# Distance-biased grouped-query attention with a low-rank expert gate and residual

A Trainium2 kernel in raw Bass, and a series of changes to it. Each change is traced through the code, then its result is given.

The kernel normalizes `x`, projects it per head group to queries, keys and values, and runs a softmax with a distance bias over the key blocks of each query block, eight groups by eight blocks. Matrix products run on the tensor engine as three products of a high and a low part, split by ScalarE on one side and by VectorE or GpSimd on the other. The probabilities of every block but the last group's last are transposed in 32x32 squares by VectorE into `squared`, carried between partition quadrants by DMA into `moved`, a view of `x_sb`, and split into `pt_hi` and `pt_lo`. Each engine runs its own program, a prologue and then a software pipeline of slots over blocks. Counting semaphores, many of whose expected values the `counter` functions compute per group and block, order the engines' work.

## The inputs

The reference program's inputs, by name, type and shape:

~~~text
L0_attn_x: float32 [2, 512, 512]
L0_attn_Wq: float32 [4096, 512]
L0_attn_Wk: float32 [1024, 512]
L0_attn_Wv: float32 [1024, 512]
L0_attn_Wo: float32 [512, 4096]
L0_attn_q_norm_w: float32 [128]
L0_attn_k_norm_w: float32 [128]
L0_ffn_A: float32 [8, 16, 512]
L0_ffn_B: float32 [8, 512, 16]
L0_ffn_Wr: float32 [8, 512]
L0_ffn_br: float32 [8]
~~~

## The kernel

This version passes the check below. Parts that the changes do not touch are left out, as marked.

~~~python
from contextlib import ExitStack
import numpy as np
import concourse.bass as bass
from concourse import mybir
F32 = mybir.dt.float32
F32R = mybir.dt.float32r
ALU = mybir.AluOpType
ACT = mybir.ActivationFunctionType
AX = mybir.AxisListType
P = 128
BATCH, SEQ, DM = 2, 512, 512
HEADS, GROUPS, HD = 32, 8, 128
HPG = HEADS // GROUPS
QB = SEQ // P
BLOCKS = BATCH * QB
UNITS = GROUPS * BLOCKS
KC = DM // P
QW = HPG * HD
NORMED = HPG + 1
QK = NORMED * HD
QKV = QK + HD
EXPERTS, RANK = 8, 16
LOW = EXPERTS * RANK
AW = 256
FFN_SCALE = 2.0 * EXPERTS
LN_EPS, RMS_EPS = 1e-5, 1e-6
MASKED = 1e30
HUGE = 3e38
WARMING = 21
BY_PE = BLOCKS - 1
TURNS = (QB - 1, *range(QB - 1))
SILU_SLOT = 4
REST_SLOT = 6
FINISH = {5: (0, 1), 6: (2, 3), 7: (4,), 8: (5,)}
QUAD = 32
QUADS = P // QUAD
LO_BY_DVE = (2, 3)
C_IDENT = 0
C_DIST = C_IDENT + P
C_SLOPE = C_DIST + SEQ
C_FACTOR = C_SLOPE + HEADS
C_END = C_FACTOR + GROUPS * NORMED
def constants():
# ... lines 44 to 54 left out
    return c
def counter(per_unit):
    n = len(per_unit)
    def value(g, t, e):
        return g * sum(per_unit) + (t // n) * sum(per_unit) + sum(per_unit[:t % n]) + e
    return value
ONE = counter([1] * BLOCKS)
TWO = counter([2] * BLOCKS)
PER_HEAD = counter([HPG] * BLOCKS)
PER_KEY_BLOCK = counter([i + 1 for i in range(QB)] * BATCH)
PER_BATCH = counter(([1] + [0] * (QB - 1)) * BATCH)
LO_POOL = counter([1, 2, 3, QB - len(LO_BY_DVE)] * BATCH)
LO_DVE = counter([0, 0, 0, len(LO_BY_DVE)] * BATCH)
MOVED = counter([16 * QUADS * QUADS] * BLOCKS)
K_AND_Q_LO = counter(([1] + [2] * (QB - 1)) * BATCH)
def keys_of(t):
    return t % QB + 1
def build(nc, x, wqkv, wo, aw, bt, br, qkw, consts, y):
    with ExitStack() as ctx:
        def sb(name, shape, dt=F32):
            return ctx.enter_context(nc.sbuf_tensor(name, [P, *shape], dt))
        def psum(name, shape):
            return ctx.enter_context(nc.psum_tensor(name, [P, *shape], F32))
        def sem(name):
            return ctx.enter_context(nc.semaphore(name))
# ... lines 80 to 91 left out
        q_full = sb("q_full", [QW])
        k_full = sb("k_full", [P])
        q_hi, q_lo = (sb(f"q_{p}", [QW], F32R) for p in ("hi", "lo"))
        k_hi, k_lo = (sb(f"k_{p}", [BATCH, SEQ], F32R) for p in ("hi", "lo"))
        v_hi, v_lo = (sb(f"v_{p}", [BATCH, QB, HD], F32R) for p in ("hi", "lo"))
        probs = sb("probs", [HPG, SEQ])
        squared = sb("squared", [QUADS, QB * HPG * QUAD])
        moved = [x_sb[:, n * QB:(n + 1) * QB, :] for n in range(2)]
        pt_hi, pt_lo = (sb(f"pt_{p}", [QB, HPG * P], F32R) for p in ("hi", "lo"))
        bt_hi, bt_lo = pt_hi[:, QB - 1, :], pt_lo[:, QB - 1, :]
        o_hi, o_lo = (sb(f"o_{p}", [HPG, P], F32R) for p in ("hi", "lo"))
        acc = sb("acc", [BLOCKS, DM])
        gate = sb("gate", [BLOCKS, DM])
        slope = sb("slope", [HPG])
# ... lines 106 to 118 left out
        logits = sb("logits", [2, EXPERTS])
        logit_max = sb("logit_max", [2])
        route = sb("route", [2, EXPERTS])
        route_sum = sb("route_sum", [2])
        route_inv = sb("route_inv", [2])
        low = probs[:, 0:2, 2 * P:4 * P].rearrange("p a (s l) -> p a s l", s=2)
        aw_raw = squared[:, :, 0:LOW + EXPERTS]
        aw_hi = wo_hi[:, 2:HPG, :].rearrange("p a (b n) -> p (a b) n", b=2)
        aw_lo = wo_lo[:, 2:HPG, :].rearrange("p a (b n) -> p (a b) n", b=2)
        lt_hi = pt_hi[:, 2, :].rearrange("p (a s n) -> p a s n", a=2, s=2)
        lt_lo = pt_lo[:, 2, :].rearrange("p (a s n) -> p a s n", a=2, s=2)
        bt_raw = gate[:, BLOCKS - 1, :]
        x_late = [w_raw[:, :, :].rearrange("p c n -> p (c n)")[:, m * DM:(m + 1) * DM] for m in range(BLOCKS - 2)]
# ... lines 132 to 173 left out
        low_turned = sem("low_turned")
        lt_hi_done = sem("lt_hi_done")
        lt_lo_done = sem("lt_lo_done")
        gate_in_done = sem("gate_in_done")
        gate_in_kept = sem("gate_in_kept")
        gate_done = sem("gate_done")
        w_hi_done = sem("w_hi_done")
        w_lo_done = sem("w_lo_done")
        wo_hi_done = sem("wo_hi_done")
        wo_lo_done = sem("wo_lo_done")
        slope_set = sem("slope_set")
        factor_set = sem("factor_set")
        qkv_ready = sem("qkv_ready")
# ... lines 187 to 199 left out
        scores_taken = sem("scores_taken")
        biased_ready = sem("biased_ready")
        exp_ready = sem("exp_ready")
        recip_ready = sem("recip_ready")
        probs_ready = sem("probs_ready")
        probs_squared = sem("probs_squared")
        probs_moved = sem("probs_moved")
        probs_turned = sem("probs_turned")
        pt_hi_ready = sem("pt_hi_ready")
        pt_lo_by_pool = sem("pt_lo_by_pool")
        pt_lo_by_dve = sem("pt_lo_by_dve")
        mix_ready = sem("mix_ready")
        o_hi_ready = sem("o_hi_ready")
# ... lines 213 to 221 left out
        def pipeline(eng, slot):
            with eng.Fori(0, GROUPS - 1) as g:
                for t in range(3, BLOCKS + 3):
                    slot(g, t, GROUPS)
            for t in range(3, BLOCKS + 3):
                slot(GROUPS - 1, t, 1)
        def here(t, left):
            return 0 <= t < BLOCKS * left
        def by_pe(t, left):
            return left == 1 and t == BY_PE
        def moved_block(t, j):
            return moved[t % 2][:, :, j * P:(j + 1) * P]
        def by_quad(part, j):
            return part[:, j, :].rearrange("p (a n) -> p a n", a=QUADS)
        def mixed(u, left):
            return mixed_by_head if by_pe(u, left) else mixed_by_quad
        def o_part(part, u, left):
            by_head = part[:, :, :]
            return by_head if by_pe(u, left) else by_head.rearrange("p h (a n) -> p h a n", a=QUADS)
        def out_bank(u, left):
            return qkv_ps[:, 0, :] if left == 1 and u == BLOCKS - 2 else out_ps[:, :]
        block = ctx.enter_context(nc.Block())
        @block.sync
        def _(sp):
            def load_x(t):
                sp.dma_start(x_sb[:, t, :], x[t * P:(t + 1) * P, :]).then_inc(x_loaded[t], 16)
            def load_w(c):
                sp.dma_start(w_raw[:, c, :], wqkv[0:1, :, c * QKV:(c + 1) * QKV].rearrange("a p n -> p (a n)")).then_inc(w_first[c], 16)
            load_x(0)
            load_w(0)
            sp.dma_start(ident, consts[:, C_IDENT:C_DIST]).then_inc(ident_loaded, 16)
            load_x(1)
            for c in range(1, KC):
                load_w(c)
            load_x(2)
            sp.dma_start(aw_raw, aw.rearrange("p (c n) -> p c n", c=KC)).then_inc(ffn_loaded, 16)
            sp.dma_start(cst[:, C_DIST:C_END], consts[:, C_DIST:C_END]).then_inc(small_loaded, 16)
            sp.dma_start(br_sb[:, :], br).then_inc(small_loaded, 16)
            sp.dma_start(qkw_sb[:, :], qkw).then_inc(small_loaded, 16)
            for t in range(3, 6):
                load_x(t)
            sp.dma_start(bt_raw, bt).then_inc(bt_loaded, 16)
            for t in range(6, BLOCKS):
                load_x(t)
            sp.dma_start(wo_raw[:, :, :].rearrange("p c n -> p (c n)"), wo[0:1].rearrange("a p n -> p (a n)")).then_inc(wo_loaded, 16)
            def move_probs(g, t):
                i, to = t % QB, moved[t % 2]
                sp.wait_ge(probs_squared, TWO(g, t, 2))
                for k in range(QUADS):
                    for q in range(QUADS):
                        sp.dma_start(to[k * QUAD:(k + 1) * QUAD, q, 0:(i + 1) * P],
                                     squared[q * QUAD:(q + 1) * QUAD, k, 0:(i + 1) * P]).then_inc(probs_moved, 16)
            def next_w(g, chunks):
                sp.wait_ge(w_lo_done, g * KC + KC)
                for c in chunks:
                    sp.dma_start(w_raw[:, c, :], wqkv[bass.ds(g + 1, 1), :, c * QKV:(c + 1) * QKV].rearrange("a p n -> p (a n)")).then_inc(w_loaded, 16)
            def next_wo(g, half):
                sp.wait_ge(wo_lo_done, g * HPG + HPG)
                sp.dma_start(wo_raw[:, 2 * half:2 * half + 2, :].rearrange("p c n -> p (c n)"),
                             wo[bass.ds(g + 1, 1), :, 2 * half * DM:2 * (half + 1) * DM].rearrange("a p n -> p (a n)")).then_inc(wo_loaded, 16)
            def slot(g, t, left):
                if here(t, left) and not by_pe(t, left):
                    move_probs(g, t)
                if left > 1 and t in (3, 4):
                    next_w(g, range(2 * (t - 3), 2 * (t - 3) + 2))
                if left > 1 and t in (6, 7):
                    next_wo(g, t - 6)
                if left == 1 and t == 3:
                    sp.wait_ge(w_lo_done, GROUPS * KC)
                    sp.dma_start(w_raw[:, :, :].rearrange("p c n -> p (c n)").rearrange("p (t n) -> p t n", n=DM),
                                 x[0:(BLOCKS - 2) * P, :].rearrange("(t p) n -> p t n", p=P)).then_inc(x_again, 16)
                if left == 1 and t == 5:
                    sp.wait_ge(wo_lo_done, GROUPS * HPG)
                    sp.dma_start(wo_raw[:, 0:2, :], x[(BLOCKS - 2) * P:BLOCKS * P, :].rearrange("(t p) n -> p t n", p=P)).then_inc(x_again, 16)
            sp.wait_ge(xt_turned, BLOCKS)
            for t in range(3):
                move_probs(0, t)
# ... lines 299 to 309 left out
        def _(pool):
            nc.gpsimd.memset(minus_half[:, :], -0.5).then_inc(half_set, 1)
            nc.gpsimd.memset(acc[:, :, :], 0.0).then_inc(acc_ready, 1)
            pool.wait_ge(half_set, 1)
            def inverse_std(t):
                pool.wait_ge(var_done, t + 1)
                nc.gpsimd.tensor_tensor(rstd[:, t:t + 1], var_eps[:, t:t + 1], minus_half[:, 0:1], ALU.pow).then_inc(rstd_done, 1)
            def split_w(group, chunks=range(KC)):
                for c in chunks:
                    pool.wait_ge(w_hi_done, group * KC + (c + 1))
                    nc.gpsimd.tensor_tensor(w_lo[:, c, :], w_raw[:, c, :], w_hi[:, c, :].bitcast(F32),
                                            ALU.subtract).then_inc(w_lo_done, 1)
            def split_wo(group, heads):
                for h in heads:
                    pool.wait_ge(wo_hi_done, group * HPG + (h + 1))
                    nc.gpsimd.tensor_tensor(wo_lo[:, h, :], wo_raw[:, h, :], wo_hi[:, h, :].bitcast(F32),
                                            ALU.subtract).then_inc(wo_lo_done, 1)
            def inverse_rms(g, u):
                pool.wait_ge(mean_sq_ready, ONE(g, u, 1))
                nc.gpsimd.tensor_tensor(inv_rms[:, :], mean_sq[:, :], minus_half[:, 0:NORMED],
                                        ALU.pow).then_inc(inv_rms_ready, 1)
            def turned_lo(g, t):
                for j in range(t % QB + 1):
                    if t % QB < QB - 1 or j not in LO_BY_DVE:
                        pool.wait_ge(pt_hi_ready, PER_KEY_BLOCK(g, t, j + 1))
                        nc.gpsimd.tensor_tensor(by_quad(pt_lo, j), moved_block(t, j), by_quad(pt_hi, j).bitcast(F32),
                                                ALU.subtract).then_inc(pt_lo_by_pool, 1)
            def finish_y(m):
                if m == 0:
                    pool.wait_ge(gate_done, 1)
                    pool.wait_ge(x_again, 32)
                pool.wait_ge(acc_ready, 1 + ONE(GROUPS - 1, m, 1))
                nc.gpsimd.tensor_tensor(acc[:, m, :], acc[:, m, :], gate[:, m, :], ALU.mult).then_inc(gated_ready, 1)
                pool.wait_ge(gated_ready, m + 1)
                nc.gpsimd.tensor_tensor(acc[:, m, :], acc[:, m, :], x_late[m], ALU.add).then_inc(y_ready, 1)
            def start_last_y():
                for k, m in enumerate((BLOCKS - 2, BLOCKS - 1)):
                    nc.gpsimd.tensor_tensor(acc[:, m, :], acc[:, m, :], gate[:, m, :], ALU.mult).then_inc(rest_gated, 1)
                    pool.wait_ge(rest_gated, k + 1)
                    nc.gpsimd.tensor_tensor(x_late[m], x_late[m], acc[:, m, :], ALU.add).then_inc(rest_ready, 1)
            def slot(g, t, left):
                w_due = t % BLOCKS in (5, 6) and here(t - t % BLOCKS + BLOCKS, left)
                if w_due and t % BLOCKS == 6:
                    split_w(g + 1, range(1, KC))
                if t % BLOCKS == 2 and here(t, left) and t > 2:
                    split_wo(g + t // BLOCKS, range(0, HPG))
                if here(t - 1, left) and not by_pe(t - 1, left):
                    turned_lo(g, t - 1)
                if w_due and t % BLOCKS == 5:
                    split_w(g + 1, range(0, 1))
                if here(t + 2, left):
                    inverse_rms(g, t + 2)
                if left == 1:
                    for m in FINISH.get(t, ()):
                        finish_y(m)
                    if t == REST_SLOT:
                        start_last_y()
            inverse_std(0)
# ... lines 368 to 372 left out
                inverse_std(t)
            inverse_rms(0, 1)
            for t in range(6, BLOCKS):
                inverse_std(t)
            split_wo(0, range(0, 2))
            inverse_rms(0, 2)
            inverse_rms(0, 3)
            split_wo(0, range(2, HPG))
            turned_lo(0, 0)
            slot(0, 2, GROUPS)
            pipeline(pool, slot)
        @block.scalar
        def _(act):
            def split_w(group, chunks):
                if 0 in chunks:
                    act.wait_ge(w_loaded, group * 16 * KC)
                for c in chunks:
                    nc.scalar.activation(w_hi[:, c, :], w_raw[:, c, :], ACT.Copy).then_inc(w_hi_done, 1)
            def split_first_w(chunks):
                for c in chunks:
                    act.wait_ge(w_first[c], 16)
                    nc.scalar.activation(w_hi[:, c, :], w_raw[:, c, :], ACT.Copy).then_inc(w_hi_done, 1)
            def split_wo(group, heads):
                act.wait_ge(wo_loaded, group * 32 + 16)
                for h in heads:
                    nc.scalar.activation(wo_hi[:, h, :], wo_raw[:, h, :], ACT.Copy).then_inc(wo_hi_done, 1)
            def turned_x_hi(t):
                act.wait_ge(xt_turned, t + 1)
                nc.scalar.activation(xt_hi[:, :, t * P:(t + 1) * P],
                                     turn_ps[:, t % 2, :].rearrange("p (c n) -> p c n", c=KC),
                                     ACT.Copy).then_inc(xt_hi_done, 1)
            def route_exp(p):
                act.wait_ge(logits_done, 2 * p + 2)
                for b in range(2):
                    nc.scalar.activation(route[:, b, :], logits[:, b, :], ACT.Exp, bias=logit_max[:, b:b + 1], scale=-1.0,
                                         accum_out=route_sum[:, b:b + 1]).then_inc(route_done, 1)
            def turned_low_hi(p):
                act.wait_ge(low_turned, p + 1)
                nc.scalar.activation(lt_hi[:, p % 2, :, :], lt_ps[p], ACT.Copy).then_inc(lt_hi_done, 1)
            def keep_gate_in(t):
                act.wait_ge(gate_in_done, t + 1)
                nc.scalar.activation(gate[:, t, :], gate_ps[t][:, :], ACT.Copy, scale=FFN_SCALE).then_inc(gate_in_kept, 1)
            def gates():
                nc.scalar.activation(gate[:, :, :], gate[:, :, :], ACT.Silu).then_inc(gate_done, 1)
            def exponentials(g, t, heads):
                n = keys_of(t) * P
                for h in heads:
                    act.wait_ge(biased_ready, PER_HEAD(g, t, h + 1))
                    nc.scalar.activation(probs[:, h, 0:n], probs[:, h, 0:n], ACT.Exp, bias=neg_max[:, h:h + 1],
                                         scale=-1.0, accum_out=total[:, h:h + 1]).then_inc(exp_ready, 1)
            def normalize_probs(g, t, heads):
                n = keys_of(t) * P
                act.wait_ge(recip_ready, TWO(g, t, heads[0] // 2 + 1))
                for h in heads:
                    nc.scalar.activation(probs[:, h, 0:n], probs[:, h, 0:n], ACT.Copy,
                                         scale=recip[:, h:h + 1]).then_inc(probs_ready, 1)
            def mixed_hi(g, u, left):
                act.wait_ge(mix_ready, ONE(g, u, 1))
                nc.scalar.activation(o_part(o_hi, u, left), mixed(u, left), ACT.Copy).then_inc(o_hi_ready, 1)
            def turned_qk_hi(g, u):
                b, ui = u // QB % BATCH, u % QB
                q_ps, k_ps = turn_ps[:, 0, :], turn_ps[:, 1, 0:P]
                act.wait_ge(qk_turned, TWO(g, u, 1))
                nc.scalar.activation(q_hi[:, :] if ui > 0 else q_full[:, :], q_ps, ACT.Copy, scale=qkw_sb[:, 0:1]).then_inc(qk_hi_ready, 1)
                act.wait_ge(qk_turned, TWO(g, u, 2))
                if ui == 0:
                    nc.scalar.activation(k_full[:, :], k_ps, ACT.Copy, scale=qkw_sb[:, 1:2]).then_inc(k_full_ready, 1)
                nc.scalar.activation(k_hi[:, b, ui * P:(ui + 1) * P], k_ps, ACT.Copy, scale=qkw_sb[:, 1:2]).then_inc(qk_hi_ready, 1)
            def square_qk(g, u):
                act.wait_ge(qkv_ready, ONE(g, u, 1))
                nc.scalar.activation(squares[:, :, :].rearrange("p h d -> p (h d)"), qkv_flat[:, 0:QK],
                                     ACT.Square).then_inc(squares_ready, 1)
            def value_hi(g, u):
                nc.scalar.activation(v_hi[:, u // QB % BATCH, u % QB, :], v_ps, ACT.Copy).then_inc(v_hi_ready, 1)
            def moved_hi(g, t):
                act.wait_ge(probs_moved, MOVED(g, t, 16 * QUADS * QUADS))
                if t > 0:
                    act.wait_ge(mix_ready, ONE(g, t, 0))
                for j in range(t % QB + 1):
                    nc.scalar.activation(by_quad(pt_hi, j), moved_block(t, j), ACT.Copy).then_inc(pt_hi_ready, 1)
            def turned_hi(n):
                act.wait_ge(probs_turned, n + 1)
                nc.scalar.activation(pt_hi[:, TURNS[n], :], turn_ps[:, n % 2, :], ACT.Copy).then_inc(pt_hi_ready, 1)
            def slot(g, t, left):
                w_due = t % BLOCKS in (5, 6) and here(t - t % BLOCKS + BLOCKS, left)
                wo_due = t % BLOCKS == 2 and here(t, left) and t > 2
                if here(t, left):
                    exponentials(g, t, range(0, 2))
                if w_due and t % BLOCKS == 6:
                    split_w(g + 1, range(1, 2))
                if here(t, left):
                    normalize_probs(g, t, range(0, 2))
                    exponentials(g, t, range(2, HPG))
                if w_due and t % BLOCKS == 6:
                    split_w(g + 1, range(2, 3))
                if wo_due:
                    act.wait_ge(out_ready, ONE(g, t - 2, 0))
                    split_wo(g + t // BLOCKS, range(0, 2))
                if here(t - 2, left) and not by_pe(t - 2, left):
                    mixed_hi(g, t - 2, left)
                if here(t, left):
                    normalize_probs(g, t, range(2, HPG))
                if w_due and t % BLOCKS == 6:
                    split_w(g + 1, range(3, KC))
                if wo_due:
                    split_wo(g + t // BLOCKS, range(2, HPG))
                if here(t + 1, left):
                    turned_qk_hi(g, t + 1)
                if here(t - 1, left) and not by_pe(t - 1, left):
                    moved_hi(g, t - 1)
                if here(t + 2, left):
                    square_qk(g, t + 2)
                    value_hi(g, t + 2)
                if w_due and t % BLOCKS == 5:
                    split_w(g + 1, range(0, 1))
                if left == 1:
                    if t == SILU_SLOT:
                        gates()
                    if t == BLOCKS:
                        for n in range(QB):
                            turned_hi(n)
                        mixed_hi(g, BLOCKS - 1, left)
# ... lines 495 to 497 left out
            turned_x_hi(1)
            act.wait_ge(ffn_loaded, 16)
            act.wait_ge(aw_zeroed, 3)
            nc.scalar.activation(aw_hi[:, :, 0:LOW + EXPERTS], aw_raw[:, :, :], ACT.Copy).then_inc(ffn_hi_done, 1)
            square_qk(0, 0)
            value_hi(0, 0)
            act.wait_ge(bt_loaded, 16)
            nc.scalar.activation(bt_hi, bt_raw, ACT.Copy).then_inc(ffn_hi_done, 1)
            route_exp(0)
            turned_x_hi(2)
# ... lines 508 to 534 left out
            exponentials(0, 1, range(2, HPG))
            normalize_probs(0, 1, range(0, 2))
            turned_qk_hi(0, 2)
            normalize_probs(0, 1, range(2, HPG))
            turned_low_hi(2)
            split_wo(0, range(2, HPG))
            square_qk(0, 3)
            value_hi(0, 3)
            keep_gate_in(4)
            turned_low_hi(3)
            keep_gate_in(5)
            keep_gate_in(6)
            keep_gate_in(7)
            moved_hi(0, 0)
# ... lines 549 to 551 left out
        def _(dve):
# ... lines 553 to 555 left out
            def moments_of(t):
                dve.wait_ge(x_loaded[t], 16)
                nc.vector.bn_stats(bn[:, t, :], x_sb[:, t, :]).then_inc(bn_done, 1)
                dve.wait_ge(bn_done, t + 1)
                nc.vector.bn_aggr(moments[:, t, :], bn[:, t, :]).then_inc(moments_done, 1)
                dve.wait_ge(moments_done, t + 1)
                nc.vector.tensor_scalar(var_eps[:, t:t + 1], moments[:, t, 1:2], LN_EPS, None, ALU.add).then_inc(var_done, 1)
            def normalize_x(t):
                dve.wait_ge(rstd_done, t + 1)
                nc.vector.tensor_scalar(x_sb[:, t, :], x_sb[:, t, :], moments[:, t, 0:1], rstd[:, t:t + 1],
                                        ALU.subtract, ALU.mult).then_inc(xn_done, 1)
            def split_first_w(c):
                dve.wait_ge(w_hi_done, c + 1)
                dve.wait_ge(w_lo_done, c)
                nc.vector.tensor_tensor(w_lo[:, c, :], w_raw[:, c, :], w_hi[:, c, :].bitcast(F32),
                                        ALU.subtract).then_inc(w_lo_done, 1)
            def turned_x_lo(t):
                dve.wait_ge(xt_hi_done, t + 1)
                nc.vector.tensor_tensor(xt_lo[:, :, t * P:(t + 1) * P],
                                        turn_ps[:, t % 2, :].rearrange("p (c n) -> p c n", c=KC),
                                        xt_hi[:, :, t * P:(t + 1) * P].bitcast(F32), ALU.subtract).then_inc(xt_lo_done, 1)
            def router_logits(p):
                dve.wait_ge(low_done, p + 1)
                for b in range(2):
                    nc.vector.tensor_tensor_reduce(logits[:, b, :], low_ps[p % 2][:, b, LOW:LOW + EXPERTS], br_sb[:, :],
                                                   -1.0, HUGE, ALU.add, ALU.min, logit_max[:, b:b + 1]).then_inc(logits_done, 1)
            def scale_low(p):
                dve.wait_ge(route_done, 2 * p + 2)
                nc.vector.reciprocal(route_inv[:, :], route_sum[:, :]).then_inc(route_inv_done, 1)
                dve.wait_ge(route_inv_done, p + 1)
                for b in range(2):
                    nc.vector.scalar_tensor_tensor(
                        out=low[:, p % 2, b, :].rearrange("p (e r) -> p e r", e=EXPERTS),
                        in0=low_ps[p % 2][:, b, 0:LOW].rearrange("p (e r) -> p e r", e=EXPERTS), scalar=route_inv[:, b:b + 1],
                        in1=route[:, b, :].unsqueeze(2).broadcast_to([P, EXPERTS, RANK]),
                        op0=ALU.mult, op1=ALU.mult).then_inc(low_scaled, 1)
            def turned_low_lo(p):
                dve.wait_ge(lt_hi_done, p + 1)
                nc.vector.tensor_tensor(lt_lo[:, p % 2, :, :], lt_ps[p], lt_hi[:, p % 2, :, :].bitcast(F32),
                                        ALU.subtract).then_inc(lt_lo_done, 1)
            def set_slope(g, t):
                if t > 0:
                    dve.wait_ge(biased_ready, PER_HEAD(g, t, 0))
                col = (g + t // BLOCKS) * HPG
                nc.vector.tensor_copy(slope[:, :], cst[:, bass.ds(col + C_SLOPE, HPG)]).then_inc(slope_set, 1)
                dve.wait_ge(slope_set, g + (t // BLOCKS + 1))
            def set_factor(g, u):
                if u > 0:
                    dve.wait_ge(inv_ready, ONE(g, u, 0))
                col = (g + u // BLOCKS) * NORMED
                nc.vector.tensor_copy(factor[:, :], cst[:, bass.ds(col + C_FACTOR, NORMED)]).then_inc(factor_set, 1)
            def bias(g, t, h):
                n = keys_of(t) * P
                dve.wait_ge(scores_ready, PER_HEAD(g, t, h + 1))
                dve.sem_inc(scores_taken, 1)
                nc.vector.tensor_tensor_reduce(
                    probs[:, h, 0:n], score_ps[:, h % 2, 0:n], cst[:, C_DIST + SEQ - n:C_DIST + SEQ],
                    slope[:, h:h + 1], HUGE, ALU.add, ALU.min, neg_max[:, h:h + 1]).then_inc(biased_ready, 1)
            def reciprocals(g, t, h):
                dve.wait_ge(exp_ready, PER_HEAD(g, t, h + 2))
                nc.vector.reciprocal(recip[:, h:h + 2], total[:, h:h + 2]).then_inc(recip_ready, 1)
            def square_probs(g, t, h):
                n = keys_of(t) * P
                dve.wait_ge(probs_ready, PER_HEAD(g, t, h + 2))
                if t > 0 and h == 0:
                    dve.wait_ge(probs_moved, MOVED(g, t, 0))
                if t >= 2 and h == 2:
                    dve.wait_ge(pt_lo_by_pool, LO_POOL(g, t - 1, 0))
                blocks = squared[:, :, :].rearrange("p k (j h n) -> p h j k n", j=QB, h=HPG)
                nc.vector.transpose(blocks[:, h:h + 2, 0:keys_of(t), :, :],
                                    probs[:, h:h + 2, 0:n].rearrange("p h (j k n) -> p h j k n", k=QUADS, n=QUAD)).then_inc(probs_squared, 1)
            def turned_qk_lo(g, u):
                b, ui = u // QB % BATCH, u % QB
                ks = slice(ui * P, (ui + 1) * P)
                q_ps, k_ps = turn_ps[:, 0, :], turn_ps[:, 1, 0:P]
                if ui > 0:
                    dve.wait_ge(qk_hi_ready, TWO(g, u, 1))
                    nc.vector.scalar_tensor_tensor(out=q_lo[:, :], in0=q_ps, scalar=qkw_sb[:, 0:1], in1=q_hi[:, :].bitcast(F32),
                                                   op0=ALU.mult, op1=ALU.subtract).then_inc(qk_lo_ready, 1)
                dve.wait_ge(qk_hi_ready, TWO(g, u, 2))
                nc.vector.scalar_tensor_tensor(out=k_lo[:, b, ks], in0=k_ps, scalar=qkw_sb[:, 1:2], in1=k_hi[:, b, ks].bitcast(F32),
                                               op0=ALU.mult, op1=ALU.subtract).then_inc(qk_lo_ready, 1)
            def mixed_lo(g, u, left):
                dve.wait_ge(o_hi_ready, ONE(g, u, 1))
                nc.vector.tensor_tensor(o_part(o_lo, u, left), mixed(u, left), o_part(o_hi, u, left).bitcast(F32),
                                        ALU.subtract).then_inc(o_lo_ready, 1)
            def mean_square(g, u):
                dve.wait_ge(squares_ready, ONE(g, u, 1))
                nc.vector.tensor_reduce(sums[:, :], squares[:, :, :], AX.X, ALU.add).then_inc(sums_ready, 1)
                dve.wait_ge(sums_ready, ONE(g, u, 1))
                nc.vector.tensor_scalar(mean_sq[:, :], sums[:, :], 1.0 / HD, RMS_EPS, ALU.mult, ALU.add).then_inc(mean_sq_ready, 1)
            def value_lo(g, u):
                b, ui = u // QB % BATCH, u % QB
                dve.wait_ge(v_hi_ready, ONE(g, u, 1))
                nc.vector.tensor_tensor(v_lo[:, b, ui, :], v_ps, v_hi[:, b, ui, :].bitcast(F32), ALU.subtract).then_inc(v_lo_ready, 1)
            def normalize_qk(g, u):
                dve.wait_ge(inv_rms_ready, ONE(g, u, 1))
                dve.wait_ge(factor_set, g + (u // BLOCKS + 1))
                nc.vector.tensor_tensor(inv[:, :], inv_rms[:, :], factor[:, :], ALU.mult).then_inc(inv_ready, 1)
                dve.wait_ge(inv_ready, ONE(g, u, 1))
                nc.vector.tensor_tensor(qk_norm[:, :, :], qkv_flat[:, 0:QK].rearrange("p (h d) -> p h d", h=NORMED),
                                        inv[:, :].unsqueeze(2).broadcast_to([P, NORMED, HD]), ALU.mult).then_inc(qk_norm_ready, 1)
            def moved_lo(g, t):
                for j in LO_BY_DVE:
                    dve.wait_ge(pt_hi_ready, PER_KEY_BLOCK(g, t, j + 1))
                    nc.vector.tensor_tensor(by_quad(pt_lo, j), moved_block(t, j), by_quad(pt_hi, j).bitcast(F32),
                                            ALU.subtract).then_inc(pt_lo_by_dve, 1)
            def turned_lo(n):
                j = TURNS[n]
                dve.wait_ge(pt_hi_ready, PER_KEY_BLOCK(GROUPS - 1, BY_PE, n + 1))
                nc.vector.tensor_tensor(pt_lo[:, j, :], turn_ps[:, n % 2, :], pt_hi[:, j, :].bitcast(F32),
                                        ALU.subtract).then_inc(pt_lo_by_dve, 1)
            def add_out(g, u, left):
                m = u % BLOCKS
                dve.wait_ge(out_ready, ONE(g, u, 1))
                nc.vector.tensor_tensor(acc[:, m, :], out_bank(u, left), acc[:, m, :], ALU.add).then_inc(acc_ready, 1)
            def last_y(m, k, share, cols):
                dve.wait_ge(rest_ready, m - (BLOCKS - 2) + 1)
                dve.wait_ge(out_ready, ONE(GROUPS - 1, BLOCKS - 2, k + 1))
                nc.vector.tensor_tensor(acc[:, m, cols], share, gate[:, m, cols], ALU.mult).then_inc(share_gated, 1)
                dve.wait_ge(share_gated, k + 1)
                nc.vector.tensor_tensor(acc[:, m, cols], acc[:, m, cols], x_late[m][:, cols], ALU.add).then_inc(last_y_ready, 1)
            def slot(g, t, left):
                if t % BLOCKS == 0 and here(t, left):
                    set_slope(g, t)
                if here(t, left):
                    bias(g, t, 0)
                    bias(g, t, 1)
                    reciprocals(g, t, 0)
                    bias(g, t, 2)
                    bias(g, t, 3)
                    if not by_pe(t, left):
                        square_probs(g, t, 0)
                if here(t - 3, left) and not (left == 1 and t > BLOCKS):
                    add_out(g, t - 3, left)
                if here(t, left):
                    reciprocals(g, t, 2)
                if here(t - 2, left) and not by_pe(t - 2, left):
                    mixed_lo(g, t - 2, left)
                if here(t, left) and not by_pe(t, left):
                    square_probs(g, t, 2)
                if here(t + 1, left):
                    turned_qk_lo(g, t + 1)
                if here(t - 1, left) and (t - 1) % QB == QB - 1 and not by_pe(t - 1, left):
                    moved_lo(g, t - 1)
                if here(t + 2, left):
                    if (t + 2) % BLOCKS == 0:
                        set_factor(g, t + 2)
                    mean_square(g, t + 2)
                    value_lo(g, t + 2)
                    normalize_qk(g, t + 2)
                if left == 1 and t == BLOCKS:
                    turned_lo(0)
                    turned_lo(1)
                    last_y(BLOCKS - 2, 0, out_bank(BLOCKS - 2, left), slice(0, DM))
                    turned_lo(2)
                    turned_lo(3)
                    mixed_lo(g, BLOCKS - 1, left)
                    for k, cols in enumerate(halves):
                        last_y(BLOCKS - 1, k + 1, score_ps[:, k, 0:DM // 2], cols)
# ... lines 716 to 781 left out
            bias(0, 1, 3)
            reciprocals(0, 1, 0)
            scale_low(3)
            turned_qk_lo(0, 2)
            reciprocals(0, 1, 2)
            turned_low_lo(2)
            mean_square(0, 3)
            value_lo(0, 3)
            turned_low_lo(3)
            square_probs(0, 1, 0)
            square_probs(0, 1, 2)
            normalize_qk(0, 3)
            dve.wait_ge(acc_ready, 1)
            slot(0, 2, GROUPS)
            pipeline(dve, slot)
        @block.tensor
        def _(pe):
            def three(out, a_hi, a_lo, b_hi, b_lo, start, stop):
                pe.matmul(out, a_hi, b_hi, start=start, stop=False)
                pe.matmul(out, a_hi, b_lo, start=False, stop=False)
                return pe.matmul(out, a_lo, b_hi, start=False, stop=stop)
            def project(g, t, chunks=range(KC)):
# ... lines 804 to 811 left out
                for c in chunks:
                    if m == 0:
                        pe.wait_ge(w_lo_done, (g + t // BLOCKS) * KC + (c + 1))
                    for bank, lo, hi in ((0, 0, QW), (1, QW, QKV)):
                        last = three(qkv_ps[:, bank, 0:hi - lo], xt_hi[:, c, rows], xt_lo[:, c, rows],
                                     w_hi[:, c, lo:hi], w_lo[:, c, lo:hi], c == 0, c == KC - 1)
                if KC - 1 in chunks:
                    last.then_inc(qkv_ready, 1)
            def turn_x(t):
                pe.wait_ge(xn_done, t + 1)
                if t == 4:
                    pe.wait_ge(qk_hi_ready, 1)
                elif t == 5:
# ... lines 825 to 844 left out
            def turn_low(p):
                pe.wait_ge(low_scaled, 2 * p + 2)
                if p == 1:
                    pe.wait_ge(biased_ready, PER_HEAD(0, 0, 3))
                elif p >= 2:
                    pe.wait_ge(biased_ready, PER_HEAD(0, 1, p + 1))
                for b in range(2):
                    tr = pe.transpose(lt_ps[p][:, b, :], low[:, p % 2, b, :], ident)
                tr.then_inc(low_turned, 1)
# ... lines 854 to 882 left out
            def turn_q(g, u):
                pe.wait_ge(qk_norm_ready, ONE(g, u, 1))
                if u < 3:
                    pe.wait_ge(xt_lo_done, (4, 6, BLOCKS)[u])
                else:
                    pe.wait_ge(qk_lo_ready, K_AND_Q_LO(g, u, 0))
                for h in range(HPG):
                    tr = pe.transpose(turn_ps[:, 0, h * P:(h + 1) * P], qk_norm[:, h, :], ident)
                tr.then_inc(qk_turned, 1)
            def turn_k(g, u):
                pe.transpose(turn_ps[:, 1, 0:P], qk_norm[:, HPG, :], ident).then_inc(qk_turned, 1)
            def turn_probs(n):
                j = TURNS[n]
                if n >= 2:
                    pe.wait_ge(pt_lo_by_dve, LO_DVE(GROUPS - 1, BY_PE, n - 1))
                if n == 0:
                    pe.wait_ge(probs_ready, PER_HEAD(GROUPS - 1, BY_PE, HPG))
                for h in range(HPG):
                    tr = pe.transpose(turn_ps[:, n % 2, h * P:(h + 1) * P], probs[:, h, j * P:(j + 1) * P], ident)
                tr.then_inc(probs_turned, 1)
# ... lines 903 to 917 left out
            def out(g, u, left):
                bank = out_bank(u, left)
                pe.wait_ge(o_lo_ready, ONE(g, u, 1))
                if not (left == 1 and u == BLOCKS - 2):
                    pe.wait_ge(acc_ready, 1 + ONE(g, u - 1, 1))
                for h in range(HPG):
                    if u % BLOCKS == 0:
                        pe.wait_ge(wo_lo_done, (g + u // BLOCKS) * HPG + (h + 1))
                    last = three(bank, o_hi[:, h, :], o_lo[:, h, :], wo_hi[:, h, :], wo_lo[:, h, :], h == 0, h == HPG - 1)
                last.then_inc(out_ready, 1)
            def last_out(g, u):
                pe.wait_ge(o_lo_ready, ONE(g, u, 1))
                pe.wait_ge(biased_ready, PER_HEAD(g, u, HPG))
                for k, cols in enumerate(halves):
                    for h in range(HPG):
                        last = three(score_ps[:, k, 0:DM // 2], o_hi[:, h, :], o_lo[:, h, :],
                                     wo_hi[:, h, cols], wo_lo[:, h, cols], h == 0, h == HPG - 1)
                    last.then_inc(out_ready, 1)
            def slot(g, t, left):
                if here(t, left):
                    scores(g, t, 0)
                    scores(g, t, 1)
                if here(t - 3, left) and not (left == 1 and t > BLOCKS):
                    out(g, t - 3, left)
                if here(t, left):
                    scores(g, t, 2)
                    scores(g, t, 3)
                if here(t - 2, left) and not by_pe(t - 2, left):
                    mix(g, t - 2, left)
                if here(t + 1, left):
                    turn_q(g, t + 1)
                    turn_k(g, t + 1)
                if here(t + 2, left):
                    project(g, t + 2)
                if left == 1 and t == BLOCKS:
                    turn_probs(0)
                    turn_probs(1)
                    out(g, BLOCKS - 2, left)
                    turn_probs(2)
                    turn_probs(3)
                    mix(g, BLOCKS - 1, left)
                    last_out(g, BLOCKS - 1)
# ... lines 960 to 1013 left out
def kernel(L0_attn_x, L0_attn_Wq, L0_attn_Wk, L0_attn_Wv, L0_attn_Wo, L0_attn_q_norm_w, L0_attn_k_norm_w,
# ... lines 1015 to 1017 left out
    def by_group(w, heads):
        return np.asarray(w).reshape(GROUPS, heads * HD, KC, P).transpose(0, 3, 2, 1)
# ... lines 1020 to 1035 left out
    args = [nc.dram_tensor(name, a.shape, mybir.dt.from_np(a.dtype), kind="ExternalInput").ap() for name, a in arrays.items()]
    y = nc.dram_tensor("y", (BLOCKS * P, DM), F32, kind="ExternalOutput").ap()
# ... lines 1038 to 1041 left out
~~~

## The check

Each version is built for the chip and then run in the instruction-level simulator with its race detector on. The run must end, and the outputs must be finite and agree with the reference within bounds. A version can fail by a data race (a PSUM bank conflict among them), a semaphore race, a deadlock, NaN or inf, wrong values, a read of memory that it has not written, or a refusal by the build. The simulator fills memory that was never written with NaN and refuses most reads of bytes that still belong to an earlier tile.

## Change 1, to the kernel above

This one passes the check and is taken as given; a later change starts from it.

~~~diff
--- before.py
+++ after.py
@@ -95,7 +95,7 @@
         k_hi, k_lo = (sb(f"k_{p}", [BATCH, SEQ], F32R) for p in ("hi", "lo"))
         v_hi, v_lo = (sb(f"v_{p}", [BATCH, QB, HD], F32R) for p in ("hi", "lo"))
         probs = sb("probs", [HPG, SEQ])
-        squared = sb("squared", [QUADS, QB * HPG * QUAD])
+        squared = sb("squared", [QB, QUADS * HPG * QUAD])
         moved = [x_sb[:, n * QB:(n + 1) * QB, :] for n in range(2)]
         pt_hi, pt_lo = (sb(f"pt_{p}", [QB, HPG * P], F32R) for p in ("hi", "lo"))
         bt_hi, bt_lo = pt_hi[:, QB - 1, :], pt_lo[:, QB - 1, :]
@@ -449,7 +449,7 @@
                 if t > 0:
                     act.wait_ge(mix_ready, ONE(g, t, 0))
                 for j in range(t % QB + 1):
-                    nc.scalar.activation(by_quad(pt_hi, j), moved_block(t, j), ACT.Copy).then_inc(pt_hi_ready, 1)
+                    nc.scalar.activation(pt_hi[:, j, :], moved[t % 2][:, j, :], ACT.Copy).then_inc(pt_hi_ready, 1)
             def turned_hi(n):
                 act.wait_ge(probs_turned, n + 1)
                 nc.scalar.activation(pt_hi[:, TURNS[n], :], turn_ps[:, n % 2, :], ACT.Copy).then_inc(pt_hi_ready, 1)
~~~

## Change 2, on top of change 1

~~~diff
--- before.py
+++ after.py
@@ -269,8 +269,8 @@
                 sp.wait_ge(probs_squared, TWO(g, t, 2))
                 for k in range(QUADS):
                     for q in range(QUADS):
-                        sp.dma_start(to[k * QUAD:(k + 1) * QUAD, q, 0:(i + 1) * P],
-                                     squared[q * QUAD:(q + 1) * QUAD, k, 0:(i + 1) * P]).then_inc(probs_moved, 16)
+                        sp.dma_start(to[k * QUAD:(k + 1) * QUAD, 0:i + 1, q * P:(q + 1) * P],
+                                     squared[q * QUAD:(q + 1) * QUAD, 0:i + 1, k * P:(k + 1) * P]).then_inc(probs_moved, 16)
             def next_w(g, chunks):
                 sp.wait_ge(w_lo_done, g * KC + KC)
                 for c in chunks:
@@ -332,7 +332,7 @@
                 for j in range(t % QB + 1):
                     if t % QB < QB - 1 or j not in LO_BY_DVE:
                         pool.wait_ge(pt_hi_ready, PER_KEY_BLOCK(g, t, j + 1))
-                        nc.gpsimd.tensor_tensor(by_quad(pt_lo, j), moved_block(t, j), by_quad(pt_hi, j).bitcast(F32),
+                        nc.gpsimd.tensor_tensor(pt_lo[:, j, :], moved[t % 2][:, j, :], pt_hi[:, j, :].bitcast(F32),
                                                 ALU.subtract).then_inc(pt_lo_by_pool, 1)
             def finish_y(m):
                 if m == 0:
@@ -621,9 +621,9 @@
                     dve.wait_ge(probs_moved, MOVED(g, t, 0))
                 if t >= 2 and h == 2:
                     dve.wait_ge(pt_lo_by_pool, LO_POOL(g, t - 1, 0))
-                blocks = squared[:, :, :].rearrange("p k (j h n) -> p h j k n", j=QB, h=HPG)
-                nc.vector.transpose(blocks[:, h:h + 2, 0:keys_of(t), :, :],
-                                    probs[:, h:h + 2, 0:n].rearrange("p h (j k n) -> p h j k n", k=QUADS, n=QUAD)).then_inc(probs_squared, 1)
+                blocks = squared[:, :, :].rearrange("p j (k h n) -> p h (j k) n", k=QUADS, h=HPG)
+                nc.vector.transpose(blocks[:, h:h + 2, 0:n // QUAD, :],
+                                    probs[:, h:h + 2, 0:n].rearrange("p h (k n) -> p h k n", n=QUAD)).then_inc(probs_squared, 1)
             def turned_qk_lo(g, u):
                 b, ui = u // QB % BATCH, u % QB
                 ks = slice(ui * P, (ui + 1) * P)
@@ -658,7 +658,7 @@
             def moved_lo(g, t):
                 for j in LO_BY_DVE:
                     dve.wait_ge(pt_hi_ready, PER_KEY_BLOCK(g, t, j + 1))
-                    nc.vector.tensor_tensor(by_quad(pt_lo, j), moved_block(t, j), by_quad(pt_hi, j).bitcast(F32),
+                    nc.vector.tensor_tensor(pt_lo[:, j, :], moved[t % 2][:, j, :], pt_hi[:, j, :].bitcast(F32),
                                             ALU.subtract).then_inc(pt_lo_by_dve, 1)
             def turned_lo(n):
                 j = TURNS[n]
~~~

The change has `square_probs`, `move_probs`, `turned_lo` and `moved_lo` address `squared`, `moved`, `pt_hi` and `pt_lo` with the key block outermost. Two things are to be checked: whether the view `blocks` puts every 32x32 square where the `move_probs` copies fetch it, and whether those copies fill `moved[t % 2][:, j, :]` in the column order that `pt_hi` and `pt_lo` need.

In `squared` a step of `k` is 4 heads x 32 = 128 columns and a step of `j` is 512, so `(j k)` in `blocks` has one even stride. `square_probs` therefore puts the square of head `h`, key block `j`, key quadrant `k` and query quadrant `q` on partitions from 32q, row `j`, columns from 128k + 32h. Its two calls per block fill rows 0 to `i` over all 512 columns. The copy for `k`, `q` takes exactly columns `k * P:(k + 1) * P` of rows `0:i + 1` on those partitions.

That copy lands on partitions from 32k, row `j`, columns from 128q + 32h. The kernel's `by_quad` orders `pt_hi[:, j, :]` the same way: quadrant times 128, then head times 32. Sixteen copies cover all 128 partitions and 512 columns of each row, and `moved_hi` waits for their 16 x 16 = 256 increments. `moved_hi`, `turned_lo` and `moved_lo` all name row `j` directly, so each low part is the remainder of its own element.

Verdict: it passes the check.

Result: the version passed the check.

## Change 3, to the kernel above

~~~diff
--- before.py
+++ after.py
@@ -681,19 +681,27 @@
                 if here(t, left):
                     bias(g, t, 0)
                     bias(g, t, 1)
+                if here(t + 1, left):
+                    if (t + 1) % BLOCKS == 0:
+                        set_factor(g, t + 1)
+                    mean_square(g, t + 1)
+                    value_lo(g, t + 1)
+                if here(t, left):
                     reciprocals(g, t, 0)
                     bias(g, t, 2)
                     bias(g, t, 3)
+                if here(t + 1, left):
+                    normalize_qk(g, t + 1)
+                if here(t, left):
+                    reciprocals(g, t, 2)
                     if not by_pe(t, left):
                         square_probs(g, t, 0)
                 if here(t - 3, left) and not (left == 1 and t > BLOCKS):
                     add_out(g, t - 3, left)
-                if here(t, left):
-                    reciprocals(g, t, 2)
+                if here(t, left) and not by_pe(t, left):
+                    square_probs(g, t, 2)
                 if here(t - 2, left) and not by_pe(t - 2, left):
                     mixed_lo(g, t - 2, left)
-                if here(t, left) and not by_pe(t, left):
-                    square_probs(g, t, 2)
                 if here(t + 1, left):
                     turned_qk_lo(g, t + 1)
                 if here(t - 1, left) and (t - 1) % QB == QB - 1 and not by_pe(t - 1, left):
~~~

The change adds `mean_square`, `value_lo` and `normalize_qk` for block `t + 1` to the vector engine's `slot`, placed earlier than the calls for block `t + 2`, which stay, and reorders `square_probs`, `reciprocals` and `mixed_lo`. Two things are to be checked: whether prologue and slots together run these three exactly once per block, and whether their waits can be met with `square_qk`, `inverse_rms` and `project` still at `t + 2`.

The vector engine's prologue still calls `mean_square(0, 3)`, `value_lo(0, 3)` and `normalize_qk(0, 3)`, then `slot(0, 2, GROUPS)`. In that slot `here(t + 1, left)` holds for block 3, so all three run for block 3 a second time.

The waits of the second round are met at once, because the first round met them. `ONE(0, 3, 1)` is 3 + 1 = 4. The second `mean_square(0, 3)` finds `squares_ready` at 4 and its `tensor_reduce` begins to write `sums`. The next wait asks `sums_ready` for 4, a count the prologue's call already waited for and got. The repeated reduction brings one more, which this wait does not ask for. `tensor_scalar` thus reads `sums` with no order after that write. The Trainium skill's VectorE page states that the drain between two VectorE instructions does not make such a read safe.

The second `normalize_qk(0, 3)` repeats the fault on `inv`, where `inv_ready` has reached 4 too. It stands behind `bias(0, 2, 3)` on the queue, so `sums` is met first.

Verdict: it fails with a data race.

Result: the version failed with a data race.

~~~text
RaceCondition: Single-core race (core 0)
READ(sums) without proper synchronization with prior op WRITE(sums) which is DVE instruction #136, but this READ is only synchronized with DVE instructions through #130.
Prior Instruction I-1599 : DVE TensorReduce wait:S[squares_ready]>=4 out=[dt.float32@sums_set:[[5, 128], [1, 5]]] in=[dt.float32@squares_set:[[640, 128], [128, 5], [1, 128]]] op=AluOpType.add axis=AxisListType.X  update:S[sums_ready]++1
[cut]
~~~

## Change 4, to the kernel above

~~~diff
--- before.py
+++ after.py
@@ -65,7 +65,8 @@
 PER_BATCH = counter(([1] + [0] * (QB - 1)) * BATCH)
 LO_POOL = counter([1, 2, 3, QB - len(LO_BY_DVE)] * BATCH)
 LO_DVE = counter([0, 0, 0, len(LO_BY_DVE)] * BATCH)
-MOVED = counter([16 * QUADS * QUADS] * BLOCKS)
+WRITTEN = counter([16 * QUADS] * BLOCKS)
+MOVED = counter([32] * BLOCKS)
 K_AND_Q_LO = counter(([1] + [2] * (QB - 1)) * BATCH)
 def keys_of(t):
     return t % QB + 1
@@ -95,8 +96,9 @@
         k_hi, k_lo = (sb(f"k_{p}", [BATCH, SEQ], F32R) for p in ("hi", "lo"))
         v_hi, v_lo = (sb(f"v_{p}", [BATCH, QB, HD], F32R) for p in ("hi", "lo"))
         probs = sb("probs", [HPG, SEQ])
-        squared = sb("squared", [QUADS, QB * HPG * QUAD])
-        moved = [x_sb[:, n * QB:(n + 1) * QB, :] for n in range(2)]
+        squared = sb("squared", [QUADS, 2, QB * HPG // 2 * QUAD])
+        turning = nc.dram_tensor("turning", (2, QUADS, P, SEQ), F32, kind="Internal").ap()
+        moved = [x_sb[:, n * QB:(n + 1) * QB, :].rearrange("p q (s n) -> p q s n", s=2) for n in range(2)]
         pt_hi, pt_lo = (sb(f"pt_{p}", [QB, HPG * P], F32R) for p in ("hi", "lo"))
         bt_hi, bt_lo = pt_hi[:, QB - 1, :], pt_lo[:, QB - 1, :]
         o_hi, o_lo = (sb(f"o_{p}", [HPG, P], F32R) for p in ("hi", "lo"))
@@ -122,7 +124,7 @@
         route_sum = sb("route_sum", [2])
         route_inv = sb("route_inv", [2])
         low = probs[:, 0:2, 2 * P:4 * P].rearrange("p a (s l) -> p a s l", s=2)
-        aw_raw = squared[:, :, 0:LOW + EXPERTS]
+        aw_raw = squared[:, :, :, :].rearrange("p k s n -> p k (s n)")[:, :, 0:LOW + EXPERTS]
         aw_hi = wo_hi[:, 2:HPG, :].rearrange("p a (b n) -> p (a b) n", b=2)
         aw_lo = wo_lo[:, 2:HPG, :].rearrange("p a (b n) -> p (a b) n", b=2)
         lt_hi = pt_hi[:, 2, :].rearrange("p (a s n) -> p a s n", a=2, s=2)
@@ -203,6 +205,7 @@
         recip_ready = sem("recip_ready")
         probs_ready = sem("probs_ready")
         probs_squared = sem("probs_squared")
+        probs_written = [sem(f"probs_written{pair}") for pair in range(2)]
         probs_moved = sem("probs_moved")
         probs_turned = sem("probs_turned")
         pt_hi_ready = sem("pt_hi_ready")
@@ -230,9 +233,9 @@
         def by_pe(t, left):
             return left == 1 and t == BY_PE
         def moved_block(t, j):
-            return moved[t % 2][:, :, j * P:(j + 1) * P]
+            return moved[t % 2][:, :, :, j * P // 2:(j + 1) * P // 2]
         def by_quad(part, j):
-            return part[:, j, :].rearrange("p (a n) -> p a n", a=QUADS)
+            return part[:, j, :].rearrange("p (a s n) -> p a s n", a=QUADS, s=2)
         def mixed(u, left):
             return mixed_by_head if by_pe(u, left) else mixed_by_quad
         def o_part(part, u, left):
@@ -266,11 +269,16 @@
             sp.dma_start(wo_raw[:, :, :].rearrange("p c n -> p (c n)"), wo[0:1].rearrange("a p n -> p (a n)")).then_inc(wo_loaded, 16)
             def move_probs(g, t):
                 i, to = t % QB, moved[t % 2]
-                sp.wait_ge(probs_squared, TWO(g, t, 2))
-                for k in range(QUADS):
+                n = (i + 1) * P // 2
+                for pair in range(2):
+                    sp.wait_ge(probs_squared, TWO(g, t, pair + 1))
                     for q in range(QUADS):
-                        sp.dma_start(to[k * QUAD:(k + 1) * QUAD, q, 0:(i + 1) * P],
-                                     squared[q * QUAD:(q + 1) * QUAD, k, 0:(i + 1) * P]).then_inc(probs_moved, 16)
+                        sp.dma_start(turning[t % 2, q, :, pair * n:(pair + 1) * n].rearrange("(k r) n -> r k n", k=QUADS),
+                                     squared[q * QUAD:(q + 1) * QUAD, :, pair, 0:n]).then_inc(probs_written[pair], 16)
+                for pair in range(2):
+                    sp.wait_ge(probs_written[pair], WRITTEN(g, t, 16 * QUADS))
+                    sp.dma_start(to[:, :, pair, 0:n],
+                                 turning[t % 2, :, :, pair * n:(pair + 1) * n].rearrange("q p n -> p q n")).then_inc(probs_moved, 16)
             def next_w(g, chunks):
                 sp.wait_ge(w_lo_done, g * KC + KC)
                 for c in chunks:
@@ -445,7 +453,7 @@
             def value_hi(g, u):
                 nc.scalar.activation(v_hi[:, u // QB % BATCH, u % QB, :], v_ps, ACT.Copy).then_inc(v_hi_ready, 1)
             def moved_hi(g, t):
-                act.wait_ge(probs_moved, MOVED(g, t, 16 * QUADS * QUADS))
+                act.wait_ge(probs_moved, MOVED(g, t, 32))
                 if t > 0:
                     act.wait_ge(mix_ready, ONE(g, t, 0))
                 for j in range(t % QB + 1):
@@ -617,12 +625,12 @@
             def square_probs(g, t, h):
                 n = keys_of(t) * P
                 dve.wait_ge(probs_ready, PER_HEAD(g, t, h + 2))
-                if t > 0 and h == 0:
-                    dve.wait_ge(probs_moved, MOVED(g, t, 0))
+                if t > 0:
+                    dve.wait_ge(probs_written[h // 2], WRITTEN(g, t, 0))
                 if t >= 2 and h == 2:
                     dve.wait_ge(pt_lo_by_pool, LO_POOL(g, t - 1, 0))
-                blocks = squared[:, :, :].rearrange("p k (j h n) -> p h j k n", j=QB, h=HPG)
-                nc.vector.transpose(blocks[:, h:h + 2, 0:keys_of(t), :, :],
+                blocks = squared[:, :, h // 2, :].rearrange("p k (j h n) -> p h j k n", j=QB, h=HPG // 2)
+                nc.vector.transpose(blocks[:, :, 0:keys_of(t), :, :],
                                     probs[:, h:h + 2, 0:n].rearrange("p h (j k n) -> p h j k n", k=QUADS, n=QUAD)).then_inc(probs_squared, 1)
             def turned_qk_lo(g, u):
                 b, ui = u // QB % BATCH, u % QB
~~~

The change routes the squared probabilities through a DRAM buffer `turning`, one head pair at a time, with new `probs_written` semaphores. Two things are to be checked: whether `squared` and each half of `turning` are overwritten only after their earlier readers have finished, and whether the pair layouts of `squared`, `turning`, `moved_block` and `by_quad` agree element by element.

Per pair, four copies of 16 bring 64 to `probs_written[pair]`. `square_probs` waits for 64 per earlier block before rewriting that half of `squared`, and `move_probs` waits for the block's 64 before reading `turning`. Block `t + 2` reuses the same half of `turning`. Its copies need `probs_squared`, hence `normalize_probs` of `t + 2`, and on ScalarE's in-order queue `moved_hi(g, t)` stands one slot earlier, waiting for the two reads, 32. Block `t + 1`'s reads cannot fill that count. They follow its own copies, spread over 16 engines by their slowest dimension of 32, and the Trainium skill's DMA page says each increment lands after every earlier write of its engine.

Transposes put head 2s + e at partition 32q + r, row `k`, pair s, column 64j + 32e. The copy makes 32k + r the row of `turning`; the read makes it the partition, with `q` the row. `moved_block` takes columns from 64j, and `by_quad` places them at 128q + 64s + 32e, which is the kernel's 128q + 32h.

Verdict: it passes the check.

Result: the version passed the check.

## Change 5, on top of change 4

~~~diff
--- before.py
+++ after.py
@@ -357,6 +357,8 @@
                     nc.gpsimd.tensor_tensor(x_late[m], x_late[m], acc[:, m, :], ALU.add).then_inc(rest_ready, 1)
             def slot(g, t, left):
                 w_due = t % BLOCKS in (5, 6) and here(t - t % BLOCKS + BLOCKS, left)
+                if here(t + 1, left):
+                    inverse_rms(g, t + 1)
                 if w_due and t % BLOCKS == 6:
                     split_w(g + 1, range(1, KC))
                 if t % BLOCKS == 2 and here(t, left) and t > 2:
@@ -365,8 +367,6 @@
                     turned_lo(g, t - 1)
                 if w_due and t % BLOCKS == 5:
                     split_w(g + 1, range(0, 1))
-                if here(t + 2, left):
-                    inverse_rms(g, t + 2)
                 if left == 1:
                     for m in FINISH.get(t, ()):
                         finish_y(m)
@@ -384,7 +384,6 @@
                 inverse_std(t)
             split_wo(0, range(0, 2))
             inverse_rms(0, 2)
-            inverse_rms(0, 3)
             split_wo(0, range(2, HPG))
             turned_lo(0, 0)
             slot(0, 2, GROUPS)
@@ -464,6 +463,9 @@
             def slot(g, t, left):
                 w_due = t % BLOCKS in (5, 6) and here(t - t % BLOCKS + BLOCKS, left)
                 wo_due = t % BLOCKS == 2 and here(t, left) and t > 2
+                if here(t + 1, left):
+                    square_qk(g, t + 1)
+                    value_hi(g, t + 1)
                 if here(t, left):
                     exponentials(g, t, range(0, 2))
                 if w_due and t % BLOCKS == 6:
@@ -476,21 +478,18 @@
                 if wo_due:
                     act.wait_ge(out_ready, ONE(g, t - 2, 0))
                     split_wo(g + t // BLOCKS, range(0, 2))
-                if here(t - 2, left) and not by_pe(t - 2, left):
-                    mixed_hi(g, t - 2, left)
                 if here(t, left):
                     normalize_probs(g, t, range(2, HPG))
                 if w_due and t % BLOCKS == 6:
                     split_w(g + 1, range(3, KC))
                 if wo_due:
                     split_wo(g + t // BLOCKS, range(2, HPG))
+                if here(t - 2, left) and not by_pe(t - 2, left):
+                    mixed_hi(g, t - 2, left)
                 if here(t + 1, left):
                     turned_qk_hi(g, t + 1)
                 if here(t - 1, left) and not by_pe(t - 1, left):
                     moved_hi(g, t - 1)
-                if here(t + 2, left):
-                    square_qk(g, t + 2)
-                    value_hi(g, t + 2)
                 if w_due and t % BLOCKS == 5:
                     split_w(g + 1, range(0, 1))
                 if left == 1:
@@ -546,8 +545,6 @@
             normalize_probs(0, 1, range(2, HPG))
             turned_low_hi(2)
             split_wo(0, range(2, HPG))
-            square_qk(0, 3)
-            value_hi(0, 3)
             keep_gate_in(4)
             turned_low_hi(3)
             keep_gate_in(5)
@@ -689,29 +686,31 @@
                 if here(t, left):
                     bias(g, t, 0)
                     bias(g, t, 1)
+                if here(t + 1, left):
+                    if (t + 1) % BLOCKS == 0:
+                        set_factor(g, t + 1)
+                    mean_square(g, t + 1)
+                    value_lo(g, t + 1)
+                if here(t, left):
                     reciprocals(g, t, 0)
                     bias(g, t, 2)
                     bias(g, t, 3)
+                if here(t + 1, left):
+                    normalize_qk(g, t + 1)
+                if here(t, left):
+                    reciprocals(g, t, 2)
                     if not by_pe(t, left):
                         square_probs(g, t, 0)
                 if here(t - 3, left) and not (left == 1 and t > BLOCKS):
                     add_out(g, t - 3, left)
-                if here(t, left):
-                    reciprocals(g, t, 2)
+                if here(t, left) and not by_pe(t, left):
+                    square_probs(g, t, 2)
                 if here(t - 2, left) and not by_pe(t - 2, left):
                     mixed_lo(g, t - 2, left)
-                if here(t, left) and not by_pe(t, left):
-                    square_probs(g, t, 2)
                 if here(t + 1, left):
                     turned_qk_lo(g, t + 1)
                 if here(t - 1, left) and (t - 1) % QB == QB - 1 and not by_pe(t - 1, left):
                     moved_lo(g, t - 1)
-                if here(t + 2, left):
-                    if (t + 2) % BLOCKS == 0:
-                        set_factor(g, t + 2)
-                    mean_square(g, t + 2)
-                    value_lo(g, t + 2)
-                    normalize_qk(g, t + 2)
                 if left == 1 and t == BLOCKS:
                     turned_lo(0)
                     turned_lo(1)
@@ -793,12 +792,9 @@
             turned_qk_lo(0, 2)
             reciprocals(0, 1, 2)
             turned_low_lo(2)
-            mean_square(0, 3)
-            value_lo(0, 3)
             turned_low_lo(3)
             square_probs(0, 1, 0)
             square_probs(0, 1, 2)
-            normalize_qk(0, 3)
             dve.wait_ge(acc_ready, 1)
             slot(0, 2, GROUPS)
             pipeline(dve, slot)
~~~

The change runs `square_qk`, `value_hi`, `inverse_rms`, `mean_square`, `value_lo` and `normalize_qk` for block `t + 1` instead of `t + 2`, drops their prologue calls for block 3, and reorders nearby work. Two things are to be checked: whether each block still gets every step once without circular waits, and whether a group's last `project` has read `w_hi[:, 0, :]` before `split_w` overwrites it.

The prologue drops block 3, `slot(0, 2, GROUPS)` takes it up, and each later slot takes `t + 1`, so each step runs once. `turn_q(g, t + 1)` stands behind block `t`'s four `scores`, and `normalize_qk(g, t + 1)` behind its four `bias` calls, so these waits close no circle.

In slot 5 `split_w(g + 1, range(0, 1))` now follows `square_qk(g, 6)`, whose `qkv_ready` covers block 6 and not `project(g, 7)`. `w_hi[:, 0, :]` is overwritten without order, a fault that waits until slot 5.

Slot 2 breaks earlier. In the version it starts from, `normalize_qk(0, 3)` came after the transposes of block 1, and its wait on `inv_ready` held the queue for one of VectorE's own later results. Now `square_probs(0, 1, 0)` reads `probs[:, 0:2, 0:256]`, and the waits between it and the write of `bias(0, 2, 0)` name `probs_ready`, `probs_written[1]` for block 0, `acc_ready` and `scores_ready`. The transpose increments `probs_squared`, which none of them names. `bias` writes `probs[:, 0, 0:384]` unordered against that read, since a place in the queue is not completion.

Verdict: it fails with a data race.

Result: the version failed with a data race.

~~~text
RaceCondition: Single-core race (core 0)
WRITE(probs) without proper synchronization with prior op READ(probs) which is DVE instruction #125, but this WRITE is only synchronized with DVE instructions through #124.
Prior Instruction I-1564 : DVE StreamTranspose wait:S[probs_written0]>=64 out=[dt.float32@squared_set:[[2048, 128], [32, 2], [64, 2], [512, 4], [1, 32]]] in=[dt.float32@probs_set:[[2048, 128], [512, 2], [1, 256]]]  update:S[probs_squared]++1
[cut]
~~~
